# A change to a kernel

A Trainium2 kernel in raw Bass. Each change is traced through the code before it is run; then its result is given, and at the end why.

## The reference

~~~python
import numpy as np
import jax
import jax.numpy as jnp
def _softmax(x, axis=-1):
    return jax.nn.softmax(x, axis=axis)
def _gelu(x):
    return jax.nn.gelu(x, approximate=True)
def _silu(x):
    return jax.nn.silu(x)
def _sigmoid(x):
    return jax.nn.sigmoid(x)
def _layernorm(x, axis=-1, eps=1e-05):
    m = jnp.mean(x, axis=axis, keepdims=True)
    v = jnp.var(x, axis=axis, keepdims=True)
    return (x - m) / jnp.sqrt(v + eps)
def _scatter_add(tgt, idx, src, axis=0):
    return tgt.at[idx].add(src)
def _segment_sum(src, seg, n):
    return jax.ops.segment_sum(src, seg, n)
kernel_name = 'mk_gnn_ffn_d1_gnn_r8_071fa7'
def setup_inputs(seed: int=0):
    np.random.seed(seed)
    _w = jnp.asarray
    def _rec_inputs():
        import jax
        import jax.numpy as jnp
        _gk = jax.random.key(seed)
        x = -0.0003713 + 1 * jax.random.normal(jax.random.fold_in(_gk, 1), (6250, 256), jnp.float32)
        src = jax.random.randint(jax.random.fold_in(_gk, 2), (100000,), 0, 6250, jnp.int32)
        dst = jnp.minimum((6250 * jax.random.uniform(jax.random.fold_in(_gk, 3), (100000,)) ** 2.0).astype(jnp.int32), 49999)
        _o = jnp.argsort(dst, stable=True)
        src = src[_o]
        dst = dst[_o]
        edge_attr_96 = -4.21973e-05 + 0.999841 * jax.random.normal(jax.random.fold_in(_gk, 12), (100000, 96), jnp.float32)
        return (x, src, dst, edge_attr_96)
    x, src, dst, edge_attr_96 = _rec_inputs()
    def _L0_gnn_setup():
        import jax, jax.numpy as jnp
        import numpy as np
        N_NODES = 6250
        N_EDGES = 100000
        EDGE_F = 96
        NODE_F = 256
        GLOB_F = 64
        HIDDEN = 1024
        N_GRAPHS = 8
        MLP_IN = NODE_F + 3 * EDGE_F + GLOB_F
        key = jax.random.key(seed)
        ks = jax.random.split(key, 9)
        x = jax.random.normal(ks[0], (N_NODES, NODE_F), dtype=jnp.float32)
        edge_attr = jax.random.normal(ks[1], (N_EDGES, EDGE_F), dtype=jnp.float32)
        u = jax.random.normal(ks[2], (N_GRAPHS, GLOB_F), dtype=jnp.float32)
        W1 = jax.random.normal(ks[3], (MLP_IN, HIDDEN), dtype=jnp.float32) * (1.0 / np.sqrt(MLP_IN))
        b1 = jax.random.normal(ks[4], (HIDDEN,), dtype=jnp.float32) * 0.01
        W2 = jax.random.normal(ks[5], (HIDDEN, NODE_F), dtype=jnp.float32) * (1.0 / np.sqrt(HIDDEN))
        b2 = jax.random.normal(ks[6], (NODE_F,), dtype=jnp.float32) * 0.01
        edge_index = jax.random.randint(ks[7], (2, N_EDGES), 0, N_NODES, dtype=jnp.int64 if jax.config.jax_enable_x64 else jnp.int32)
        batch = jnp.sort(jax.random.randint(ks[8], (N_NODES,), 0, N_GRAPHS, dtype=jnp.int32))
        return {'x': x, 'edge_attr': edge_attr, 'u': u, 'W1': W1, 'b1': b1, 'W2': W2, 'b2': b2, 'edge_index': edge_index, 'batch': batch}
    _L0_gnn_all = _L0_gnn_setup()
    _L0_gnn_in = {k: v for k, v in _L0_gnn_all.items() if k in ('u', 'W1', 'b1', 'W2', 'b2')}
    del _L0_gnn_all
    def _L0_ffn_setup():
        import jax, jax.numpy as jnp
        import numpy as np
        B, S, H, F, E, K = (8, 512, 256, 512, 16, 2)
        EPS = 1e-05
        key = jax.random.key(seed)
        ks = jax.random.split(key, 9)
        sc = 0.02
        return {'x': jax.random.normal(ks[0], (B, S, H), dtype=jnp.float32), 'gate_w': jax.random.normal(ks[1], (H, E), dtype=jnp.float32) * sc, 'gate_b': jnp.zeros((E,), dtype=jnp.float32), 'w1': jax.random.normal(ks[2], (E, H, F), dtype=jnp.float32) * sc, 'b1': jnp.zeros((E, F), dtype=jnp.float32), 'w2': jax.random.normal(ks[3], (E, F, H), dtype=jnp.float32) * sc, 'b2': jnp.zeros((E, H), dtype=jnp.float32), 'gamma': jnp.ones((H,), dtype=jnp.float32), 'beta': jnp.zeros((H,), dtype=jnp.float32)}
    _L0_ffn_all = _L0_ffn_setup()
    _L0_ffn_in = {k: v for k, v in _L0_ffn_all.items() if k in ('gate_w', 'gate_b', 'w1', 'b1', 'w2', 'b2', 'gamma', 'beta')}
    del _L0_ffn_all
    return {'x': x, 'src': src, 'dst': dst, 'edge_attr_96': edge_attr_96, 'L0_gnn_u': _L0_gnn_in['u'], 'L0_gnn_W1': _L0_gnn_in['W1'], 'L0_gnn_b1': _L0_gnn_in['b1'], 'L0_gnn_W2': _L0_gnn_in['W2'], 'L0_gnn_b2': _L0_gnn_in['b2'], 'L0_ffn_gate_w': _L0_ffn_in['gate_w'], 'L0_ffn_gate_b': _L0_ffn_in['gate_b'], 'L0_ffn_w1': _L0_ffn_in['w1'], 'L0_ffn_b1': _L0_ffn_in['b1'], 'L0_ffn_w2': _L0_ffn_in['w2'], 'L0_ffn_b2': _L0_ffn_in['b2'], 'L0_ffn_gamma': _L0_ffn_in['gamma'], 'L0_ffn_beta': _L0_ffn_in['beta']}
def reference(x, src, dst, edge_attr_96, L0_gnn_u, L0_gnn_W1, L0_gnn_b1, L0_gnn_W2, L0_gnn_b2, L0_ffn_gate_w, L0_ffn_gate_b, L0_ffn_w1, L0_ffn_b1, L0_ffn_w2, L0_ffn_b2, L0_ffn_gamma, L0_ffn_beta):
    import jax
    import jax.numpy as jnp
    def _L0_gnn_ref(x, edge_attr, u, W1, b1, W2, b2, edge_index, batch):
        import jax, jax.numpy as jnp
        import numpy as np
        N_NODES = 6250
        N_EDGES = 100000
        EDGE_F = 96
        NODE_F = 256
        GLOB_F = 64
        HIDDEN = 1024
        N_GRAPHS = 8
        MLP_IN = NODE_F + 3 * EDGE_F + GLOB_F
        col = edge_index[1]
        n = x.shape[0]
        out1 = jax.ops.segment_sum(edge_attr, col, num_segments=n)
        cnt = jax.ops.segment_sum(jnp.ones((edge_attr.shape[0], 1), edge_attr.dtype), col, num_segments=n)
        out2 = jax.ops.segment_max(edge_attr, col, num_segments=n)
        out2 = jnp.where(cnt > 0, out2, jnp.zeros_like(out2))
        out3 = out1 / jnp.maximum(cnt, 1.0)
        h = jnp.concatenate([x, out1, out2, out3, u[batch]], axis=1)
        h = jax.nn.relu(h @ W1 + b1) @ W2 + b2
        return h + x
    def _L0_ffn_ref(x, gate_w, gate_b, w1, b1, w2, b2, gamma, beta):
        import jax, jax.numpy as jnp
        import numpy as np
        B, S, H, F, E, K = (8, 512, 256, 512, 16, 2)
        EPS = 1e-05
        gate_logits = x @ gate_w + gate_b
        topk_vals, topk_idx = jax.lax.top_k(gate_logits, K)
        topk_w = jax.nn.softmax(topk_vals, axis=-1)
        h = jax.nn.relu(jnp.einsum('bsh,ehf->bsef', x, w1) + b1)
        expert_out = jnp.einsum('bsef,efh->bseh', h, w2) + b2
        sel = jnp.take_along_axis(expert_out, topk_idx[:, :, :, None], axis=2)
        moe = jnp.sum(topk_w[..., None] * sel, axis=2)
        y = x + moe
        mu = jnp.mean(y, axis=-1, keepdims=True)
        var = jnp.var(y, axis=-1, keepdims=True)
        return (y - mu) / jnp.sqrt(var + EPS) * gamma + beta
    edge_index = jnp.stack([src, dst])
    batch0 = jnp.zeros((6250,), jnp.int32)
    x = x + _L0_gnn_ref(_layernorm(x, axis=-1), edge_attr_96, L0_gnn_u, L0_gnn_W1, L0_gnn_b1, L0_gnn_W2, L0_gnn_b2, edge_index, batch0)
    x = x + _L0_ffn_ref(_layernorm(x, axis=-1)[None], L0_ffn_gate_w, L0_ffn_gate_b, L0_ffn_w1, L0_ffn_b1, L0_ffn_w2, L0_ffn_b2, L0_ffn_gamma, L0_ffn_beta)[0]
    return x
_drawn_inputs = setup_inputs
def setup_inputs(seed=0):
    import zlib
    import numpy as np
    out = dict(_drawn_inputs(seed))
    spreads = {'L0_ffn_gate_b': (0.0, 0.384),
     'L0_ffn_b1': (0.0, 0.8),
     'L0_ffn_b2': (0.0, 0.367),
     'L0_ffn_gamma': (1.0, 0.2),
     'L0_ffn_beta': (0.0, 0.274)}
    factors = {'L0_gnn_b1': 8.0, 'L0_gnn_b2': 8.0, 'L0_ffn_w1': 3.094}
    for name, (base, spread) in spreads.items():
        noise = np.random.default_rng([zlib.crc32(name.encode()), seed]).standard_normal(out[name].shape)
        drawn = base * np.exp(spread * noise) if base else spread * noise
        out[name] = jnp.asarray(drawn.astype(out[name].dtype))
    for name, factor in factors.items():
        out[name] = (out[name] * factor).astype(out[name].dtype)
    return out
~~~

## The kernel

This version passes the check below. Parts that the changes do not touch are left out, as marked.

~~~python
from contextlib import ExitStack
import concourse.bass as bass
from concourse import mybir
ALU = mybir.AluOpType
ACT = mybir.ActivationFunctionType
AX_X = mybir.AxisListType.X
F32 = mybir.dt.float32
I32 = mybir.dt.int32
U32 = mybir.dt.uint32
P = 128
FMAX = 3.4028234663852886e38
EPS = 1e-5
ROUND = 12582912.0
class Area:
    def __init__(self, mem, lo, hi):
        self.mem, self.at, self.hi = mem, lo, hi
    def take(self, *shape, parts=P, dt=F32):
        n = 1
        for s in shape:
            n *= s
        assert self.at + n <= self.hi, (self.at, n, self.hi)
        ap = self.mem[0:parts, self.at:self.at + n]
        self.at += n + n % 2
        if dt is not F32:
            ap = ap.bitcast(dt)
        if len(shape) > 1:
            names = [f"d{i}" for i in range(len(shape))]
            sizes = {k: v for k, v in zip(names[1:], shape[1:])}
            ap = ap.rearrange(f"p ({' '.join(names)}) -> p {' '.join(names)}", **sizes)
        return ap
class Steps:
    def __init__(self, eng, sem, base=0):
        self.eng, self.sem, self.base, self.n = eng, sem, base, 0
    def mark(self, ins):
        ins.then_inc(self.sem, 1)
        self.n += 1
        return self.n
    def wait(self, n=None):
        self.eng.wait_ge(self.sem, self.base + (self.n if n is None else n))
def in_pairs(eng, n, body, ahead=0, first=0):
    pairs = (n - ahead) // 2
    with eng.Fori(first // 2, pairs) as g:
        body(g * 2, g, 0)
        body(g * 2 + 1, g, 1)
    for i in range(2 * pairs, n):
        body(i, i // 2, i % 2)
def after(i, g, b, n=1):
    return i + n, g + (b + n) // 2, (b + n) % 2
def gnn_moe_kernel(nc, x, dst, edge_attr, u, gW1, gb1, gW2, gb2, gate_w, gate_b,
                   ew1, eb1, ew2, eb2, gamma, beta, out):
    N, D = x.shape
    E, EF = edge_attr.shape
    GF = u.shape[1]
    HID = gW1.shape[1]
    NX, _, FF = ew1.shape
    NT = 125
    TILES = N // NT
    MACROS = TILES // 2
    M = 2 * NT
    DC, HC, FC = D // P, HID // P, FF // P
    T = 80
    PIECES = E // T
    CHUNKS = -(-PIECES // P)
    FULL = CHUNKS - 1
# ... lines 65 to 73 stand in the diff
    LAG = 14
    OB = 5
    EJ = NX * TILES
    HID_U = D + 3 * EF
    LINKS = [(lo, min(lo + 512, CHUNKS * P)) for lo in range(0, CHUNKS * P, 512)]
    assert TILES * NT == N and PIECES * T == E and ROWS * ROWE == E and TILES % SB == 0
# ... lines 80 to 86 stand in the diff
    ys_d = nc.dram_tensor("expert_rows", [SLOT_TILES * P, D], F32).ap()
    def by_macro(t):
        return t.rearrange("(i a p) d -> i p a d", a=2, p=NT)
    def by_tile(t):
        return t.rearrange("(i p) d -> i p d", p=NT)
    dst2 = dst.rearrange("(r c) -> r c", c=ROWE)
    dst_rows = dst.rearrange("(q t) -> q t", t=T)
    edges_q = edge_attr.rearrange("(q t) f -> q t f", t=T)
    sum_q = s_sum.rearrange("(q t) f -> q t f", t=T)
    max_q = s_max.rearrange("(q t) f -> q t f", t=T)
    with ExitStack() as ctx:
# ... lines 98 to 104 stand in the diff
        k = Area(mem, 0, KEPT)
        ident = k.take(P)
# ... lines 107 to 113 stand in the diff
        cbias = k.take(HC)
        b2bc = k.take(2, D, parts=NT)
# ... lines 116 to 121 left out
        node = k.take(TILES, parts=NT)
        firsts, inrow, endn, startn, has, cp, cb, rch, tA, tB = (k.take(TILES, parts=NT) for _ in range(10))
# ... lines 124 to 133 stand in the diff
        gatei = k.take(MACROS, parts=1, dt=I32)
        posU = k.take(2, TILES, parts=NT, dt=U32)
        slotU = k.take(SLOT_TILES, dt=U32)
# ... lines 137 to 155 left out
        Lx = [a.take(2, D, parts=NT) for _ in range(2)]
        Ln = [a.take(2, D, parts=NT) for _ in range(2)]
        Lg = [a.take(2, D, parts=NT) for _ in range(2)]
        Lb = [a.take(2, D, parts=NT) for _ in range(2)]
# ... lines 160 to 171 stand in the diff
        GC = [a.take(2, 2 * EF, parts=NT) for _ in range(2)]
        IXn = [a.take(2, 2, parts=NT, dt=U32) for _ in range(2)]
        CS = [a.take(2, EF, parts=NT) for _ in range(2)]
        diff, take_c, take_p = (a.take(2, EF, parts=NT) for _ in range(3))
        RAW = [a.take(2, 2, EF, parts=NT) for _ in range(2)]
        NB = [a.take(2, 3, EF, parts=NT) for _ in range(2)]
# ... lines 178 to 188 stand in the diff
        a = Area(mem, WORK, WORK_END)
        rowI = a.take(ROWS, parts=1, dt=I32)
        rowF = a.take(ROWS, parts=1)
# ... lines 192 to 202 stand in the diff
        a = Area(mem, KEPT, X2T_AT)
        Oa, Ob, Rk, ioe = (a.take(TILES, NX, parts=NT) for _ in range(4))
# ... lines 205 to 231 left out
        def bank(n, lo=0, hi=512, parts=P):
            return ps[0:parts, n * 512 + lo:n * 512 + hi]
# ... lines 234 to 248 stand in the diff
        st_sum = sem("sum_stored")
        st_max = [sem(f"max_stored{i}") for i in range(2)]
        st_car = [sem(f"carry_stored{i}") for i in range(2)]
        chunk_done = sem("chunk_in_dram")
        gathered = [sem(f"gathered{i}") for i in range(2)]
        diffed, picked = sem("diffed"), sem("picked")
        pick_step = sem("pick_step")
# ... lines 256 to 262 stand in the diff
        x2_st = [sem(f"x2_rows_stored{i}") for i in range(2)]
        x2_rows, x2_stored, x2_turned, x2_out, logits, logits_out, eb2_loaded = sem("x2_rows"), sem("x2_stored"), sem("x2_turned"), sem("x2_turned_out"), sem("logits"), sem("logits_out"), sem("eb2_loaded")
# ... lines 265 to 273 left out
        pos_copied, er_read = sem("pos_copied"), sem("combine_rows_read")
# ... lines 275 to 277 left out
        c_step, c_var, c_sd, c_nm, c_norm, c_last, c_out = (sem(f"combine_{n}") for n in ("step", "var", "sd", "shift", "norm", "last", "out"))
# ... lines 279 to 281 left out
        def hold(eng, sem, value):
            eng.wait_ge(sem, value)
            eng.sem_inc(passed, 1)
# ... lines 285 to 292 left out
        def _(sp):
            sp.dma_start(Dst[:, 0:FULL, :], dst_rows[0:FULL * P, :].rearrange("(s p) t -> p s t", p=P)).then_inc(ld_dst, 16)
            sp.dma_start(Dst[0:LASTP, FULL, :], dst_rows[FULL * P:PIECES, :]).then_inc(ld_dst, 16)
            sp.dma_start(Eb[0][:], edges_q[0:P]).then_inc(e_got[0], 16)
            sp.dma_start(rowI, dst2[:, 0:1].rearrange("r o -> o r"), allow_slow_non_contiguous=True).then_inc(ld_dst, 16)
            sp.dma_start(tailI, dst_rows[:, T - 1:T].rearrange("r o -> o r"), allow_slow_non_contiguous=True).then_inc(ld_dst, 16)
            sp.dma_start(Eb[1][:], edges_q[P:2 * P]).then_inc(e_got[1], 16)
            def edge_chunk(s, g, b):
# ... lines 301 to 310 left out
                sp.sem_inc(chunk_done, 1)
                if not isinstance(s, int) or s + 2 < CHUNKS:
                    more = LASTP if isinstance(s, int) and s + 2 == FULL else P
                    sp.dma_start(Eb[b][0:more], edges_q[bass.ds((s + 2) * P, more)]).then_inc(e_got[b], 16)
# ... lines 315 to 319 left out
                expert_weights(e)
# ... lines 321 to 328 stand in the diff
                sp.dma_start(by_macro(x1b_d)[bass.ds(i, 1)], Lb[b]).then_inc(x1b_stored[b], 16)
                sp.wait_ge(x2_rows, i + 1)
# ... lines 331 to 338 stand in the diff
            sp.wait_ge(x1b_stored[0], (MACROS - MACROS // 2 + 1) * 16)
            sp.wait_ge(x1b_stored[1], (MACROS // 2 + 1) * 16)
            sp.wait_ge(x2_st[0], (MACROS - MACROS // 2 + 1) * 16)
            sp.wait_ge(x2_st[1], (MACROS // 2 + 1) * 16)
            sp.sem_inc(x2_stored, 1)
# ... lines 344 to 353 left out
            sp.sem_inc(ys_all, 1)
# ... lines 355 to 369 left out
        def _(pool):
# ... lines 371 to 385 left out
            pool.affine_select(out=upper, in_=upper, compare_op=ALU.is_gt, fill=0.0, base=0,
                               pattern=[[1, NT]], channel_multiplier=-1)
            pool.affine_select(out=shift, in_=shift, compare_op=ALU.not_equal, fill=1.0, base=1,
# ... lines 389 to 402 stand in the diff
            s1.mark(pool.tensor_scalar(rstd, dev2, 1.0 / D, EPS, ALU.mult, ALU.add))
            s1.wait()
# ... lines 405 to 412 stand in the diff
                pool.tensor_copy(IXn[b], IX[:, bass.ds(2 * i, 2), :]).then_inc(ix_copied, 1)
                pool.wait_ge(ix_copied, i + 1)
                hold(pool, chunk_done, level * LEVEL)
                for lv in range(1, LEVELS + 1):
                    edges, pieces = min(E, lv * LEVEL * P * T), min(PIECES, lv * LEVEL * P)
                    with pool.If(level == lv):
                        for a in range(2):
                            last, before = (bass.IndirectOffsetOnAxis(IXn[b][:, a, n:n + 1], 0) for n in range(2))
# ... lines 421 to 427 stand in the diff
                pool.wait_ge(joined, i + 1)
# ... lines 429 to 432 left out
                pool.tensor_tensor(take_p, GM[b], take_p, ALU.mult).then_inc(picked, 1)
                pool.wait_ge(picked, i + 1)
                pool.tensor_tensor(RAW[b][:, :, 1, :], take_c, take_p, ALU.add).then_inc(joined, 1)
# ... lines 436 to 438 left out
            pool.sem_inc(joined, 1)
# ... lines 440 to 443 left out
            def slot_rows(i, g, b):
# ... lines 445 to 447 left out
                pool.indirect_dma_start(out=XG[b], out_offset=None, in_=x2_d,
                                        in_offset=bass.IndirectOffsetOnAxis(slot_now[b], 0)).then_inc(xg_got[b], 16)
            in_pairs(pool, SLOT_TILES, slot_rows)
            pool.wait_ge(ys_all, 1)
            def expert_rows(i, g, b):
# ... lines 453 to 455 left out
                for m in range(CB):
                    for kk in range(2):
                        pool.indirect_dma_start(out=ER[b][:, kk, m, :], out_offset=None, in_=ys_d,
                                                in_offset=bass.IndirectOffsetOnAxis(pos_now[b][:, kk, m:m + 1], 0)).then_inc(er_got[b], 16)
            in_pairs(pool, TILES // CB, expert_rows)
        @block.scalar
# ... lines 462 to 515 stand in the diff
                    act.activation(CS[b][:, a, :], GC[b][:, a, 0:EF], ACT.Identity, scale=cp[:, bass.ds(2 * i + a, 1)])
                hold(act, diffed, i + 1)
                for a in range(2):
                    act.activation(take_p[:, a, :], diff[:, a, :], ACT.Sign, scale=cp[:, bass.ds(2 * i + a, 1)]).then_inc(pick_step, 1)
# ... lines 520 to 522 left out
                act.activation(take_p, take_c, ACT.Identity, bias=ones[0:NT, 0:1], scale=-1.0).then_inc(carried, 1)
            def mask_rows(i, g, b):
                act.wait_ge(joined, i + 2)
# ... lines 526 to 531 stand in the diff
                act.wait_ge(turned, i + 3)
                act.activation(XT[b], bank(0, 0, DC * M).rearrange("p (c n) -> p c n", c=DC), ACT.Identity)
                act.activation(AT[b][:, 0:2, :], bank(1, 0, 2 * M, EF).rearrange("p (s n) -> p s n", s=2), ACT.Identity)
                act.activation(AT[b][:, 2, :], bank(2, 0, M, EF), ACT.Identity).then_inc(turned_out, 1)
            def relu(i, g, hc):
                act.wait_ge(h_psum, i * HC + hc + 1)
                if hc == 0:
                    act.wait_ge(g_psum, 2 * i + 2)
                act.activation(H[:, hc, :], bank(3 + hc % 2, 0, M), ACT.Relu, bias=cbias[:, hc:hc + 1]).then_inc(h_ready, 1)
            def root(r, b):
                act.wait_ge(var2_ready, r + 1)
                act.activation(sd_now[b], mvt2[b][:, :, 1], ACT.Sqrt, bias=epsc[0:NT]).then_inc(sd2_ready, 1)
            def take_x2(r, b):
                act.wait_ge(x2_turned, r + 3)
                act.wait_ge(logits, r + 1)
                act.activation(x2T[b], bank(7, 0, DC * M).rearrange("p (c n) -> p c n", c=DC), ACT.Identity).then_inc(x2_out, 1)
            def take_logits(r, b):
                act.wait_ge(logits, r + 3)
                act.activation(Lo[:, bass.ds(2 * r, 2), :], bank(7, 0, 2 * NX, NT).rearrange("p (a e) -> p a e", a=2),
                               ACT.Identity).then_inc(logits_out, 1)
            def gnn_step(i, g, b, route_too=True):
                more = not isinstance(i, int) or i + 1 < MACROS
# ... lines 554 to 562 left out
                if route_too:
                    take_logits(r, 0)
# ... lines 565 to 583 stand in the diff
            in_pairs(act, LAG, lambda i, g, b: gnn_step(i, g, b, route_too=False))
# ... lines 585 to 595 left out
            def expert_relu(i, g, b):
# ... lines 597 to 599 left out
                for c in range(FC):
                    ins = act.activation(hT[b][:, c, :], bank(4 + b, c * P, (c + 1) * P), ACT.Relu,
                                         bias=eb1c[:, bass.ds(e, 1), c])
                ins.then_inc(h2_ready, 1)
            in_pairs(act, SLOT_TILES, expert_relu)
            def combine_norm(i, g, b):
                act.wait_ge(c_var, i + 1)
                act.activation(sdc[b], mvc[b][:, :, 1], ACT.Sqrt, bias=epsc[0:NT]).then_inc(c_sd, 1)
                act.wait_ge(c_nm, i + 1)
                act.wait_ge(c_last, i + 1)
# ... lines 610 to 614 left out
        def _(pe):
            for sm, n in ((turned, 2), (turned_out, 1), (h_ready, 2), (g_psum, 2), (g_out, 1), (logits, 2), (x2_out, 1), (logits_out, 1),
                          (hot_used, 2), (x2_turned, 2), (xt_psum, 2), (xt_ready, 2), (h1_ready, 2), (h2_ready, 2), (y_psum, 2), (y_ready, 2)):
                pe.sem_inc(sm, n)
            pe.wait_ge(consts, 1)
            pe.wait_ge(heads_f, 1)
            pe.matmul(bank(0, 0, ROWS, NT), ones[0:1, 0:NT], rowF, start=True, stop=True).then_inc(bc_firsts, 1)
# ... lines 622 to 631 left out
            pe.matmul(bank(5, 1, TILES, NT), corner, endn[:, 0:TILES - 1], start=False, stop=True).then_inc(starts_psum, 1)
# ... lines 633 to 643 left out
            def layer1(i, g, b, between=None):
                pe.wait_ge(turned_out, i + 2)
                for hc in range(HC):
                    pe.wait_ge(h_ready, i * HC + hc + 1)
# ... lines 648 to 655 left out
            def layer2(i, g, b, between=None):
                pe.wait_ge(h_ready, i * HC + HC + 2)
# ... lines 658 to 710 left out
            pe.matmul(slots, zeros[0:NT, 0:P], ones[0:NT, 0:SLOT_TILES], start=False, stop=True).then_inc(slots_psum, 1)
# ... lines 712 to 751 left out
            turn_slots(1, 0, 1)
            expert1(0, 0, 0)
# ... lines 754 to 760 stand in the diff
                dve.sem_inc(sm, 16)
            st = Steps(dve, dve_setup)
# ... lines 763 to 784 left out
            def edges(s, g, b):
                parts = LASTP if isinstance(s, int) and s == FULL else P
                now = bass.ds(s, 1)
                dve.wait_ge(e_got[b], (g + 1) * 16)
                dve.wait_ge(st_sum, (s + 1) * 16)
                for f in range(EF):
                    ins = dve.tensor_tensor_scan(out=Sb[0:parts, :, f], data0=Kk[0:parts, now, :].rearrange("p o t -> p (o t)"), data1=Eb[b][0:parts, :, f],
                                                 initial=0.0, op0=ALU.mult, op1=ALU.add)
                ins.then_inc(sum_scanned, 1)
                for f in range(EF):
                    ins = dve.tensor_tensor_scan(out=Eb[b][0:parts, :, f], data0=Kx[0:parts, now, :].rearrange("p o t -> p (o t)"), data1=Eb[b][0:parts, :, f],
                                                 initial=-FMAX, op0=ALU.min, op1=ALU.max)
                ins.then_inc(max_scanned, 1)
                dve.wait_ge(sum_scanned, s + 1)
                dve.wait_ge(max_scanned, s + 1)
                s1 = Steps(dve, carry_step, s * 22)
                for n, rows in enumerate((Sb, Eb[b])):
                    for q in range(4):
                        s1.mark(dve.transpose(CT[b][32 * n:32 * n + 32, :, 32 * q:32 * q + 32],
                                              rows[32 * q:32 * q + 32, T - 1, :].rearrange("p (b c) -> p b c", b=3)))
                s1.wait()
                for n, (mask, o0, o1) in enumerate(((L[0:32], ALU.mult, ALU.add), (L[32:64], ALU.min, ALU.max))):
                    for r in range(3):
                        s1.mark(dve.tensor_tensor_scan(out=CT[b][32 * n:32 * n + 32, r, :], data0=mask[:, bass.ds(s * P, P)], data1=CT[b][32 * n:32 * n + 32, r, :],
                                                       initial=CT[1 - b][32 * n:32 * n + 32, r, P - 1:P], op0=o0, op1=o1))
                s1.wait()
                for n in range(2):
                    for q in range(4):
                        s1.mark(dve.transpose(CR[b][32 * q:32 * q + 32, n, :].rearrange("p (b c) -> p b c", b=3),
                                              CT[b][32 * n:32 * n + 32, :, 32 * q:32 * q + 32]))
                s1.wait()
                assert s1.n == 22
                dve.sem_inc(carry_ready, 1)
# ... lines 818 to 820 left out
            dve.sem_inc(dve_search, 1)
            with dve.Fori(0, TILES) as j:
                dve.wait_ge(dve_search, j + 1)
                dve.scalar_tensor_tensor(out=junk[:, 0:ROWS], in0=bank(0, 0, ROWS, NT), scalar=node[:, bass.ds(j, 1)],
                                         in1=ones[0:NT, 0:ROWS], op0=ALU.is_le, op1=ALU.mult,
                                         accum_out=firsts[:, bass.ds(j, 1)]).then_inc(dve_search, 1)
            dve.wait_ge(dve_search, TILES + 1)
# ... lines 828 to 841 stand in the diff
            op(dve.tensor_tensor(tA, endn, startn, ALU.subtract))
            op(dve.tensor_scalar(has, tA, 1.0, None, ALU.min))
# ... lines 844 to 862 left out
            dve.sem_inc(index_ready, 1)
# ... lines 864 to 873 stand in the diff
                s1.mark(dve.tensor_tensor(Lg[b], Lg[b], Ln[b], ALU.add))
                s1.wait()
                s1.mark(dve.tensor_tensor(Lg[b], Lg[b], Lx[b], ALU.add))
                s1.wait()
                for a in range(2):
                    s1.mark(dve.bn_stats(stat[2 * b + a], Lg[b][:, a, :]))
                dve.tensor_tensor(Lb[b], Lg[b], betabc, ALU.add).then_inc(x1b_ready, 1)
                hold(dve, ln_step, i * 7 + s1.n)
                for a in range(2):
                    s1.mark(dve.bn_aggr(mvt2[b][:, a, :], stat[2 * b + a]))
                s1.wait()
                dve.sem_inc(var2_ready, 1)
                assert s1.n == 7
            def norm2_write(i, g, b):
                dve.wait_ge(sd2_ready, i + 1)
                dve.reciprocal(rs_now[b], sd_now[b]).then_inc(rs2_ready, 1)
                dve.wait_ge(rs2_ready, i + 1)
# ... lines 891 to 897 left out
                dve.sem_inc(ln_read, 1)
# ... lines 899 to 909 left out
            dve.wait_ge(chunk_done, CHUNKS)
# ... lines 911 to 915 left out
            dve.wait_ge(logits_out, MACROS + 1)
# ... lines 917 to 927 left out
            dve.tensor_tensor(both.rearrange("p e j -> p j e"), Oa, Ob, ALU.add).then_inc(prefix_in, 1)
# ... lines 929 to 958 left out
            for kk in range(2):
                def hi_rows(n, g, b, kk=kk):
                    dve.wait_ge(hot_used, n + 1 + kk * (TILES // OB))
                    dve.tensor_tensor(OL[b], spread(numbers[0:NT], 1, OB), spread(loq[:, kk, bass.ds(n * OB, OB)], 2, P), ALU.is_equal)
                    for m in range(OB):
                        j = bass.ds(n * OB + m, 1)
                        ins = dve.scalar_tensor_tensor(out=OH[b][:, m, :], in0=numbers[0:NT, 0:SLOT_TILES], scalar=hiq[:, kk, j],
# ... lines 966 to 969 left out
            dve.tensor_copy(slotU, bank(0, 0, SLOT_TILES)).then_inc(slots_ready, 1)
# ... lines 971 to 974 left out
            dve.sem_inc(dve_free, 1)
            def take_slots(i, g, b):
                dve.wait_ge(xt_psum, i + 3)
                dve.tensor_copy(XgT[b].rearrange("p c n -> p (c n)"), bank(b, 0, DC * P)).then_inc(xt_ready, 1)
            def take_hidden(i, g, b):
                dve.wait_ge(h1_psum, i + 1)
                dve.tensor_copy(hraw[b], bank(2 + b)).then_inc(h1_ready, 1)
            def take_y(i, g, b):
# ... lines 983 to 985 left out
                dve.tensor_tensor(YO[b], bank(6 + b, 0, D), eb2bc[:, bass.ds(e, 1), :].rearrange("p o d -> p (o d)"), ALU.add).then_inc(y_ready, 1)
# ... lines 987 to 997 left out
            def combine(i, g, b):
# ... lines 999 to 1006 left out
                dve.sem_inc(er_read, 1)
# ... lines 1008 to 1013 left out
                dve.sem_inc(c_var, 1)
# ... lines 1015 to 1019 left out
                dve.sem_inc(c_nm, 1)
                assert s1.n == 4 * CB + 2
            def finish(i, g, b):
                dve.wait_ge(c_norm, i + 1)
                dve.wait_ge(out_stored[b], (g + 1) * 16)
                dve.tensor_tensor(Y4[b], Y3[b], spread(gammabc, 1, CB), ALU.mult).then_inc(c_last, 1)
                dve.wait_ge(c_last, i + 3)
# ... lines 1027 to 1054 left out
~~~

## The check

Each version is built for the chip and then run in the instruction-level simulator with its race detector on. The run must end, and the outputs must be finite and agree with the reference within bounds. A version can fail by a data race, a semaphore race, a deadlock, NaN or inf, wrong values, a read of memory that it has not written, or a refusal by the build. The simulator fills memory that was never written with NaN and refuses most reads of bytes that still belong to an earlier tile. The race detector takes semaphore waits and drains, with what follows from them, as order. Queue order serves between TensorE's matmuls and transposes, except in the row-tile case below; on another engine it does not order a compute instruction's write after an earlier compute instruction's read, whatever the distance. It also counts as data races, when nothing orders them, two engines on one PSUM bank and 32-partition quadrant, reads included; two matmuls from different row tiles of one tiling mode into one bank and quadrant; and two Pool instructions in which different Q7 cores both read or both write the same 16 partitions, the cores being counted from each operand's start partition. A wait on an engine's compute instruction covers its earlier compute instructions. Most reads of SBUF or PSUM bytes last written under another tensor's name are refused, padding included.

## Change 1, to the kernel above

~~~diff
--- before.py
+++ after.py
@@ -65,9 +65,10 @@
     LASTP = PIECES - FULL * P
     LEVEL = 1
     LEVELS = CHUNKS // LEVEL
-    ROWS = 250
+    ROWS = 500
     ROWE = E // ROWS
-    SB = 5
+    SB = TILES // 2
+    XB = 10
     SLOT_TILES = (2 * N - NX) // P + NX
     EW = DC * FF + FC * D
     CB = 5
@@ -80,7 +81,6 @@
     s_sum = nc.dram_tensor("run_sum", [E, EF], F32).ap()
     s_max = nc.dram_tensor("run_max", [E, EF], F32).ap()
     carry = nc.dram_tensor("piece_carry", [PIECES, 2 * EF], F32).ap()
-    xln_d = nc.dram_tensor("x_normed", [N, D], F32).ap()
     gnn_d = nc.dram_tensor("gnn_out", [N, D], F32).ap()
     x2_d = nc.dram_tensor("x2_normed", [N, D], F32).ap()
     x1b_d = nc.dram_tensor("x1_plus_beta", [N, D], F32).ap()
@@ -98,7 +98,7 @@
         def sem(name):
             return ctx.enter_context(nc.semaphore(name))
         TOTAL = 53200
-        KEPT = 5000
+        KEPT = 5160
         mem = ctx.enter_context(nc.sbuf_tensor("mem", [P, TOTAL], F32))
         A1 = KEPT + 3 * T * EF
         ROUTE_END = 18400
@@ -107,7 +107,7 @@
         upper = k.take(NT, parts=NT)
         shift = k.take(NT, parts=NT)
         corner = k.take(NT, parts=NT)
-        ones = k.take(ROWE)
+        ones = k.take(ROWS)
         zeros = k.take(P)
         numbers = k.take(P)
         b1col = k.take(HC)
@@ -124,10 +124,9 @@
         wsel = k.take(2, TILES, parts=NT)
         IX = k.take(TILES, 2, parts=NT, dt=U32)
         rowU = k.take(TILES, parts=NT, dt=U32)
-        row_now = [k.take(1, parts=NT, dt=U32) for _ in range(SB)]
         rstd, nmr, rpow = (k.take(TILES, parts=NT) for _ in range(3))
         stat = [k.take(6, parts=NT) for _ in range(4)]
-        sum_now = [k.take(2, parts=NT) for _ in range(2)]
+        sum_now = [k.take(XB, parts=NT) for _ in range(2)]
         nmean, dev2 = (k.take(TILES, parts=NT) for _ in range(2))
         Lo = k.take(TILES, NX, parts=NT)
         gatef = k.take(MACROS, parts=1)
@@ -160,12 +159,14 @@
         X2T_AT = ROUTE_END - 2 * (DC * M + 2 * D)
         EARLY = (LN2 - ROUTE_END) // EW
         a = Area(mem, A1, TOTAL)
+        W_AT = a.at
         W1x = a.take(DC, HID)
         W1a = a.take(3, HID, parts=EF)
+        W2 = a.take(HC, D)
         W1u = a.take(HID, parts=GF)
         u0 = a.take(1, parts=GF)
-        W2 = a.take(HC, D)
         WORK = a.at
+        XR = [a.take(2, D, parts=NT) for _ in range(2)]
         XN = [a.take(2, D, parts=NT) for _ in range(2)]
         GM = [a.take(2, EF, parts=NT) for _ in range(2)]
         GS = [a.take(2, EF, parts=NT) for _ in range(2)]
@@ -178,11 +179,11 @@
         XT = [a.take(DC, M) for _ in range(2)]
         AT = [a.take(3, M, parts=EF) for _ in range(2)]
         H = a.take(HC, M)
-        GO = [a.take(2, D, parts=NT) for _ in range(2)]
+        GO = a.take(2, D, parts=NT)
         WORK_END = a.at
         Dst = a.take(CHUNKS, T, dt=I32)
         Kk = a.take(CHUNKS, T)
-        Kx = a.take(CHUNKS, T)
+        Kx = Dst.bitcast(F32)
         L = a.take(CHUNKS * P, parts=64)
         CT = [a.take(3, P, parts=64) for _ in range(2)]
         CR = [a.take(2, EF) for _ in range(2)]
@@ -192,11 +193,11 @@
         tailI = a.take(PIECES, parts=1, dt=I32)
         tailF = a.take(PIECES, parts=1)
         Lrow = a.take(CHUNKS * P, parts=1)
-        SR = [a.take(ROWE, parts=NT, dt=I32) for _ in range(SB)]
+        SR = a.take(SB, ROWE, parts=NT, dt=I32)
+        junk = a.take(ROWS, parts=NT)
+        a = Area(mem, W_AT, WORK)
+        XA = [a.take(XB, D, parts=NT) for _ in range(2)]
         dropped = [a.take(D, parts=NT) for _ in range(2)]
-        XA = [a.take(2, D, parts=NT) for _ in range(2)]
-        XO = [a.take(2, D, parts=NT) for _ in range(2)]
-        junk = a.take(ROWE, parts=NT)
         a = Area(mem, X2T_AT, ROUTE_END)
         x2T = [a.take(DC, M) for _ in range(2)]
         X2now = [a.take(2, D, parts=NT) for _ in range(2)]
@@ -234,15 +235,12 @@
         ld_dst, ld_par, consts, consts_step = sem("ld_dst"), sem("ld_par"), sem("consts_ready"), sem("consts_step")
         dve_setup, dve_search, dve_counts = sem("dve_setup"), sem("firsts_counted"), sem("rows_counted")
         bc_firsts, bc_tails, heads_f, tails_f = sem("firsts_spread"), sem("tails_spread"), sem("firsts_float"), sem("tails_float")
-        rows_ready, row_copied, row_read = sem("rows_ready"), sem("row_copied"), sem("row_read")
-        row_got = [sem(f"row_got{i}") for i in range(SB)]
+        rows_ready, row_read = sem("rows_ready"), sem("row_read")
+        row_got = sem("rows_got")
         ends_ready, starts_psum, index_ready = sem("ends_ready"), sem("starts_psum"), sem("index_ready")
         cbias_psum, cbias_ready = sem("cbias_psum"), sem("cbias_ready")
-        xb_got = [sem(f"x_again_got{i}") for i in range(2)]
         stats_step, var_ready, norm1_step, rstd_ready = sem("moments_step"), sem("deviations_ready"), sem("norm1_step"), sem("rstd_ready")
         xa_got = [sem(f"xa_got{i}") for i in range(2)]
-        xo_ready = sem("xo_ready")
-        xo_stored = [sem(f"xo_stored{i}") for i in range(2)]
         setup_done = sem("setup_done")
         e_got = [sem(f"edges_got{i}") for i in range(2)]
         sum_scanned, max_scanned, carry_step, carry_ready = sem("sum_scanned"), sem("max_scanned"), sem("carry_step"), sem("carry_ready")
@@ -256,7 +254,7 @@
         ix_copied, carried, joined, node_rows = sem("ix_copied"), sem("carried"), sem("joined"), sem("node_rows")
         turned, turned_out = sem("turned"), sem("turned_out")
         h_psum, h_ready, g_psum, g_out = sem("h_psum"), sem("h_ready"), sem("g_psum"), sem("g_out")
-        go_stored = [sem(f"gnn_rows_stored{i}") for i in range(2)]
+        go_stored = sem("gnn_rows_stored")
         ln_got = [sem(f"norm2_rows_got{i}") for i in range(2)]
         ln_read, ln_step, x1b_ready = sem("norm2_rows_read"), sem("norm2_step"), sem("x1b_ready")
         x1b_stored = [sem(f"x1b_stored{i}") for i in range(2)]
@@ -321,8 +319,7 @@
             def norm2_rows(i, g, b):
                 sp.wait_ge(ln_read, i + 1)
                 sp.dma_start(Lx[b], by_macro(x)[bass.ds(i, 1)]).then_inc(ln_got[b], 16)
-                sp.dma_start(Ln[b], by_macro(xln_d)[bass.ds(i, 1)]).then_inc(ln_got[b], 16)
-                sp.wait_ge(go_stored[b], (g + 2) * 16)
+                sp.wait_ge(go_stored, (i + 2) * 16)
                 sp.dma_start(Lg[b], by_macro(gnn_d)[bass.ds(i, 1)]).then_inc(ln_got[b], 16)
             def norm2_load_and_store(i, g, b):
                 sp.wait_ge(x1b_ready, i + 1)
@@ -331,8 +328,6 @@
                 sp.dma_start(by_macro(x2_d)[bass.ds(i, 1)], X2now[b]).then_inc(x2_st[b], 16)
                 if not isinstance(i, int) or i + 2 < MACROS:
                     norm2_rows(*after(i, g, b, 2))
-            sp.wait_ge(xo_stored[0], (MACROS - MACROS // 2 + 1) * 16)
-            sp.wait_ge(xo_stored[1], (MACROS // 2 + 1) * 16)
             norm2_rows(0, 0, 0)
             norm2_rows(1, 0, 1)
             in_pairs(sp, MACROS, norm2_load_and_store, ahead=2)
@@ -389,14 +384,6 @@
                                pattern=[[-1, NT]], channel_multiplier=1)
             pool.affine_select(out=corner, in_=corner, compare_op=ALU.not_equal, fill=1.0, base=-(NT - 1),
                                pattern=[[-1000, NT]], channel_multiplier=1).then_inc(consts, 1)
-            pool.wait_ge(rows_ready, 1)
-            with pool.Fori(0, TILES // SB) as g:
-                for b in range(SB):
-                    hold(pool, row_read, g * SB + b + 1)
-                    pool.tensor_copy(row_now[b], rowU[:, bass.ds(g * SB + b, 1)]).then_inc(row_copied, 1)
-                    hold(pool, row_copied, g * SB + b + 1)
-                    pool.indirect_dma_start(out=SR[b], out_offset=None, in_=dst2,
-                                            in_offset=bass.IndirectOffsetOnAxis(row_now[b], 0)).then_inc(row_got[b], 16)
             s1 = Steps(pool, norm1_step)
             pool.wait_ge(var_ready, 1)
             s1.mark(pool.memset(rpow, -0.5))
@@ -405,8 +392,15 @@
             s1.mark(pool.tensor_tensor(rstd, rstd, rpow, ALU.pow))
             s1.wait()
             pool.tensor_tensor(nmr, nmean, rstd, ALU.mult).then_inc(rstd_ready, 1)
+            pool.wait_ge(rows_ready, 1)
+            for half in range(2):
+                if half:
+                    pool.wait_ge(row_read, SB + 1)
+                for m in range(SB):
+                    pool.indirect_dma_start(out=SR[:, m, :], out_offset=None, in_=dst2,
+                                            in_offset=bass.IndirectOffsetOnAxis(rowU[:, half * SB + m:half * SB + m + 1], 0)).then_inc(row_got, 16)
             pool.wait_ge(index_ready, 1)
-            pool.wait_ge(setup_done, 2)
+            pool.wait_ge(setup_done, 1)
             def gather(i, g, b):
                 level = pool.value_load(gatei[0:1, bass.ds(i, 1)], min_val=1, max_val=LEVELS)
                 hold(pool, turned, i + 1)
@@ -421,7 +415,7 @@
                             pool.indirect_dma_start(out=GM[b][:, a, :], out_offset=None, in_=s_max[0:edges], in_offset=last).then_inc(gathered[b], 16)
                             pool.indirect_dma_start(out=GS[b][:, a, :], out_offset=None, in_=s_sum[0:edges], in_offset=last).then_inc(gathered[b], 16)
                             pool.indirect_dma_start(out=GC[b][:, a, :], out_offset=None, in_=carry[0:pieces], in_offset=before).then_inc(gathered[b], 16)
-                pool.dma_start(XN[b], by_macro(xln_d)[bass.ds(i, 1)]).then_inc(gathered[b], 16)
+                pool.dma_start(XR[b], by_macro(x)[bass.ds(i, 1)]).then_inc(gathered[b], 16)
             def join(i, g, b):
                 before = GC[b][:, :, EF:2 * EF]
                 pool.wait_ge(gathered[b], (g + 1) * 7 * 16)
@@ -462,54 +456,37 @@
         def _(act):
             def param(dst_ap, src, slow=False):
                 act.dma_start(dst_ap, src, allow_slow_non_contiguous=slow).then_inc(ld_par, 16)
+            for b in range(2):
+                act.dma_start(XA[b], x.rearrange("(i a p) d -> i p a d", a=XB, p=NT)[b:b + 1]).then_inc(xa_got[b], 16)
             param(W1u, gW1[HID_U:HID_U + GF, :])
             param(u0, u[0:1, :].rearrange("o g -> g o"), slow=True)
             param(b1col, gb1.rearrange("(c p) -> p c", p=P), slow=True)
-            param(W1x, gW1[0:D, :].rearrange("(c p) h -> p c h", p=P))
-            param(W1a, gW1[D:D + 3 * EF, :].rearrange("(s f) h -> f s h", f=EF))
-            param(W2, gW2.rearrange("(c p) d -> p c d", p=P))
             param(b2bc, spread(row(gb2, NT), 1, 2))
             param(betabc, spread(row(beta, NT), 1, 2))
             param(gammabc, row(gamma, NT))
             param(gwt, gate_w.rearrange("(c p) e -> p c e", p=P))
             param(gbbc, row(gate_b, NT))
             param(eb1c, eb1.rearrange("e (c p) -> p e c", p=P), slow=True)
-            for sm in (xo_stored[0], xo_stored[1], go_stored[0], go_stored[1]):
-                act.sem_inc(sm, 16)
-            for b in range(2):
-                act.dma_start(XA[b], by_macro(x)[b:b + 1]).then_inc(xa_got[b], 16)
-            def moments(i, g, b):
-                s1 = Steps(act, stats_step, i * 5)
-                act.wait_ge(xa_got[b], (g + 1) * 16)
-                for a in range(2):
-                    s1.mark(act.activation(dropped[a], XA[b][:, a, :], ACT.Identity, scale=-1.0 / D, accum_out=sum_now[b][:, a:a + 1]))
-                hold(act, stats_step, i * 5 + 2)
-                for a in range(2):
-                    s1.mark(act.activation(dropped[a], XA[b][:, a, :], ACT.Square, bias=sum_now[b][:, a:a + 1], accum_out=dev2[:, bass.ds(2 * i + a, 1)]))
-                s1.mark(act.activation(nmean[:, bass.ds(2 * i, 2)], sum_now[b], ACT.Identity))
+            act.sem_inc(go_stored, 16)
+            def moments(i, b, more):
+                s1 = Steps(act, stats_step, i * (2 * XB + 1))
+                act.wait_ge(xa_got[b], (i // 2 + 1) * 16)
+                for a in range(XB):
+                    s1.mark(act.activation(dropped[a % 2], XA[b][:, a, :], ACT.Identity, scale=-1.0 / D, accum_out=sum_now[b][:, a:a + 1]))
+                    act.wait_ge(stats_step, s1.base + s1.n - (a < XB - 1))
+                for a in range(XB):
+                    s1.mark(act.activation(dropped[a % 2], XA[b][:, a, :], ACT.Square, bias=sum_now[b][:, a:a + 1], accum_out=dev2[:, XB * i + a:XB * i + a + 1]))
+                    act.wait_ge(stats_step, s1.base + s1.n - (a < XB - 1))
+                s1.mark(act.activation(nmean[:, XB * i:XB * i + XB], sum_now[b], ACT.Identity))
                 s1.wait()
-                if not isinstance(i, int) or i + 2 < MACROS:
-                    act.dma_start(XA[b], by_macro(x)[bass.ds(i + 2, 1)]).then_inc(xa_got[b], 16)
-            in_pairs(act, MACROS, moments, ahead=2)
-            act.wait_ge(stats_step, 5 * MACROS)
+                if more:
+                    act.dma_start(XA[b], x.rearrange("(i a p) d -> i p a d", a=XB, p=NT)[i + 2:i + 3]).then_inc(xa_got[b], 16)
+            for i in range(TILES // XB):
+                moments(i, i % 2, i + 2 < TILES // XB)
             act.sem_inc(var_ready, 1)
-            for b in range(2):
-                act.dma_start(XA[b], by_macro(x)[b:b + 1]).then_inc(xb_got[b], 16)
-            act.wait_ge(rstd_ready, 1)
-            def norm1(i, g, b):
-                act.wait_ge(xb_got[b], (g + 1) * 16)
-                act.wait_ge(xo_stored[b], (g + 1) * 16)
-                for a in range(2):
-                    act.activation(XO[b][:, a, :], XA[b][:, a, :], ACT.Identity, bias=nmr[:, bass.ds(2 * i + a, 1)],
-                                   scale=rstd[:, bass.ds(2 * i + a, 1)]).then_inc(xo_ready, 1)
-                act.wait_ge(xo_ready, 2 * i + 2)
-                act.dma_start(by_macro(xln_d)[bass.ds(i, 1)], XO[b]).then_inc(xo_stored[b], 16)
-                if not isinstance(i, int) or i + 2 < MACROS:
-                    act.dma_start(XA[b], by_macro(x)[bass.ds(i + 2, 1)]).then_inc(xb_got[b], 16)
-            in_pairs(act, MACROS, norm1, ahead=2)
-            act.wait_ge(xo_stored[0], (MACROS - MACROS // 2 + 1) * 16)
-            act.wait_ge(xo_stored[1], (MACROS // 2 + 1) * 16)
-            act.sem_inc(setup_done, 1)
+            param(W1x, gW1[0:D, :].rearrange("(c p) h -> p c h", p=P))
+            param(W1a, gW1[D:D + 3 * EF, :].rearrange("(s f) h -> f s h", f=EF))
+            param(W2, gW2.rearrange("(c p) d -> p c d", p=P))
             def carry_in(i, g, b):
                 act.wait_ge(gathered[b], (g + 1) * 7 * 16)
                 for a in range(2):
@@ -526,6 +503,7 @@
                 for a in range(2):
                     j = bass.ds(2 * i + a, 1)
                     act.activation(NB[b][:, a, 0:2, :], RAW[b][:, a, :, :], ACT.Identity, scale=has[:, j])
+                    act.activation(XN[b][:, a, :], XR[b][:, a, :], ACT.Identity, bias=nmr[:, j], scale=rstd[:, j])
                     ins = act.activation(NB[b][:, a, 2, :], RAW[b][:, a, 0, :], ACT.Identity, scale=rch[:, j])
                 ins.then_inc(node_rows, 1)
             def take_turned(i, g, b):
@@ -565,19 +543,20 @@
                     root(r + 2, 0)
                 if more:
                     take_turned(*after(i, g, b))
-                act.wait_ge(go_stored[b], (g + 1) * 16)
+                act.wait_ge(go_stored, (i + 1) * 16)
                 for a in range(2):
                     act.wait_ge(g_psum, 2 * i + a + 3)
-                    ins = act.activation(GO[b][:, a, :], bank(5 + a, 0, D, NT), ACT.Identity)
+                    ins = act.activation(GO[:, a, :], bank(5 + a, 0, D, NT), ACT.Identity)
                     if route_too and a == 0:
                         take_x2(r + 1, 1)
                 ins.then_inc(g_out, 1)
                 act.wait_ge(g_out, i + 2)
-                act.dma_start(by_macro(gnn_d)[bass.ds(i, 1)], GO[b]).then_inc(go_stored[b], 16)
+                act.dma_start(by_macro(gnn_d)[bass.ds(i, 1)], GO).then_inc(go_stored, 16)
                 if route_too:
                     take_logits(r + 1, 1)
                     root(r + 3, 1)
             act.wait_ge(cbias_ready, 1)
+            act.wait_ge(rstd_ready, 1)
             carry_in(0, 0, 0)
             mask_rows(0, 0, 0)
             take_turned(0, 0, 0)
@@ -754,7 +733,7 @@
             in_pairs(pe, SLOT_TILES, expert_step, ahead=2)
         @block.vector
         def _(dve):
-            for sm, n in ((row_read, SB), (ln_read, 2), (er_read, 2), (c_last, 2)):
+            for sm, n in ((row_read, 1), (ln_read, 2), (er_read, 2), (c_last, 2)):
                 dve.sem_inc(sm, n)
             for sm in (x1b_stored[0], x1b_stored[1], yo_stored[0], yo_stored[1], out_stored[0], out_stored[1],
                        x2_st[0], x2_st[1], st_sum):
@@ -828,14 +807,17 @@
             op(dve.tensor_scalar(firsts, firsts, 1.0, 0.0, ALU.subtract, ALU.max))
             dve.tensor_copy(rowU, firsts).then_inc(rows_ready, 1)
             edges(1, 0, 1)
-            with dve.Fori(0, TILES // SB) as g:
-                for b in range(SB):
-                    dve.wait_ge(row_got[b], (g + 1) * 16)
-                    dve.wait_ge(row_read, g * SB + b + SB)
-                    dve.scalar_tensor_tensor(out=junk, in0=SR[b], scalar=node[:, bass.ds(g * SB + b, 1)],
-                                             in1=ones[0:NT], op0=ALU.is_le, op1=ALU.mult,
-                                             accum_out=inrow[:, bass.ds(g * SB + b, 1)]).then_inc(row_read, 1)
-            dve.wait_ge(row_read, TILES + SB)
+            def in_row(half):
+                dve.wait_ge(row_got, (half + 1) * SB * 16)
+                with dve.Fori(0, SB) as m:
+                    dve.wait_ge(row_read, m + half * SB + 1)
+                    dve.scalar_tensor_tensor(out=junk[:, 0:ROWE], in0=SR[:, bass.ds(m, 1), :].rearrange("p o e -> p (o e)"), scalar=node[:, bass.ds(half * SB + m, 1)],
+                                             in1=ones[0:NT, 0:ROWE], op0=ALU.is_le, op1=ALU.mult,
+                                             accum_out=inrow[:, bass.ds(half * SB + m, 1)]).then_inc(row_read, 1)
+            in_row(0)
+            edges(2, 1, 0)
+            in_row(1)
+            dve.wait_ge(row_read, TILES + 1)
             dve.scalar_tensor_tensor(out=endn, in0=firsts, scalar=float(ROWE), in1=inrow, op0=ALU.mult, op1=ALU.add).then_inc(ends_ready, 1)
             dve.wait_ge(starts_psum, 1)
             op(dve.tensor_copy(startn, bank(5, 0, TILES, NT)))
@@ -864,10 +846,11 @@
             dve.wait_ge(cbias_psum, 1)
             dve.tensor_tensor(cbias, bank(4, 0, HC), b1col, ALU.add).then_inc(cbias_ready, 1)
             dve.sem_inc(setup_done, 1)
-            in_pairs(dve, CHUNKS, edges, ahead=2, first=2)
+            edges(3, 1, 1)
+            in_pairs(dve, CHUNKS, edges, ahead=2, first=4)
             def norm2(i, g, b):
                 s1 = Steps(dve, ln_step, i * 7)
-                dve.wait_ge(ln_got[b], (g + 1) * 48)
+                dve.wait_ge(ln_got[b], (g + 1) * 32)
                 dve.wait_ge(x1b_stored[b], (g + 1) * 16)
                 s1.mark(dve.tensor_tensor(Lg[b], Lg[b], b2bc, ALU.add))
                 s1.wait()
~~~

### Trace

1. Hunks in order.
- Constants: `ROWS` 250→500, so `ROWE` 400→200; `SB` 5→25; `XB = 10`.
- DRAM `xln_d` removed.
- `KEPT` 5000→5160; `ones` widened to `ROWS`; `row_now` removed; `sum_now` widened to `XB`.
- W area reordered; `XR` added; `GO` single; `Kx = Dst.bitcast(F32)`.
- Setup overlays: `SR` one block of 25x200; `XA` and `dropped` moved over the weights; `XO` gone.
- Semaphores: `row_got` and `go_stored` become single; `row_copied`, `xb_got`, `xo_*` removed.
- SP: the `Ln[b]` load is removed; the `go_stored` wait becomes `(i + 2) * 16`; the `xo_stored` waits are removed.
- Pool: rstd comes before the row gathers; the gathers are unrolled in two halves; the `setup_done` wait falls from 2 to 1; `XR` is loaded from `x`.
- ACT: `moments` works by tens; `norm1` is removed; W1x, W1a and W2 load later; `XN` is computed in `mask_rows`; one `GO`.
- DVE: `row_read` starts at 1; `in_row` in two halves; edges 2 and 3 are hoisted; the `ln_got` wait goes from 48 to 32 per trip.

2. Space. KEPT grows by 100 (`ones`) + 16 (`sum_now`) − 10 (`row_now`, five padded to 2) = 106 words, against 160 allowed. A1 = 5160 + 23040 = 28200. Weights: 2048+3072+2048+1024+2 = 8194, so WORK = 36394. WORK contents: 1024+1024+384+384+768+8+384+576+768+1152+1000+1500+2000+512 = 11484, so WORK_END = 47878. Then 800+800+1280+768+384 = 4032 gives 51910 words, 1290 words (5160 bytes) below 53200. Setup in WORK: 500+500+1250+1250+1280+5000+500 = 10280 ≤ 11484. `XA` plus `dropped` = 5120+512 = 5632 ≤ 8194. Everything fits.

3. Does the new `XA` overlay collide with parameters loaded early? `XA` covers words 0–5119 of the area (W1x, W1a) and `dropped` covers 5120–5631 (start of W2). W1u begins at 7168, so its early load is clear. The loads of W1x, W1a and W2 are issued after the last `s1.wait()`, at 4·21+21 = 105, which covers every ACT read of both `XA` buffers. Closed.

4. `moments`, trip i=0: the first loop marks a=0 and waits 0, then a=1 and waits 1, so a=2 reuses `dropped[0]` only once a=0 has finished; a=9 waits 10. The squares read `sum_now` after that. a=9 of the second loop waits 20, and nmean is step 21. Trip i=2: base 42, `xa_got[0]` ≥ 32, one reload before it. Trip i=4: `XB * i + a` reaches 49. The view `(i a p)` makes tile 10i+a, which agrees with `by_macro`. Only ACT increments `stats_step`, so no wait is ambiguous.

5. Row gathers. Half 0 raises `row_got` to 25·16 = 400 and DVE waits 400. Pool's second half waits `row_read` ≥ 26 = 1 + 25, so `SR` is overwritten only after all 25 reads, and no second-half increment can meet the first wait. The m=0 trip of half 1 waits 26, the last trip 50, and the final wait 51 matches `TILES + 1`. `junk[:, 0:ROWE]` has width 200 and the search uses 500 of `bank(0, 0, ROWS, NT)`, within 512 fp32. `ROWE` also scales `endn`, consistently. The count holds.

6. Does Pool's new order wait in a circle? It waits `var_ready` from ACT, whose `moments` needs only its own loads. DVE reaches `edges(2, 1, 0)` after the first `in_row`; it needs `e_got[0]` ≥ 32 and `st_sum` ≥ 48, from SP's chunks 0 and 1, whose scans are already done. `edges(3, 1, 1)` follows, then Fori 2..3 gives s=4..7 and the tail 8, 9: each of ten chunks once. No cycle appears in the printed lines.

7. `setup_done` at 1: is WORK still in use when Pool starts to gather? ACT's setup buffers are now outside WORK. DVE's increment comes after `row_read` 51 and `starts_psum`, so `SR`, `junk` and `rowF` are finished. It closes.

8. `Kx` on `Dst`: the lines that form Kk and Kx are left out, so whether `Dst` is read after Kx is first written cannot be seen. No finding is drawn from it.

9. `XR`/`XN`. `gather` waits `hold(pool, turned, i + 1)`; `turned` starts at 2, so macro i−2 has been turned before `XR[b]` is reloaded. ACT's `XN` write stands before the last activation, which carries `node_rows`, and ACT waits `rstd_ready` once before `carry_in(0, 0, 0)`. `gathered` still counts 7 transfers. PE's own wait before it turns `XN` is left out; `NB` is written in the same block and needs the same wait.

10. `GO`: start 16, trip 0 waits 16, trip 1 waits 32, trip 24 waits 400. SP for macro i waits (i+2)·16, which is the store of macro i. Single buffer, ordered.

11. Who now writes `Ln`? The removed SP line was `sp.dma_start(Ln[b], by_macro(xln_d)...)`, and the DVE wait fell to 32, matching the two remaining loads `Lx` and `Lg`. DVE nevertheless still executes `s1.mark(dve.tensor_tensor(Lg[b], Lg[b], Ln[b], ALU.add))`, which is a context line of the last hunk. Could a new writer stand elsewhere? ACT writes `XN`, not `Ln`; no added line names `Ln`, and the omitted lines are the same as those of a version in which this DMA supplied the value. The normalised-x residual of `return h + x` is therefore never supplied.

12. What do those bytes hold? `Lx` to `Lb` are taken in an area whose opening line is left out. `EARLY = (LN2 - ROUTE_END) // EW` puts LN2 above 18400, and the span KEPT..A1 is exactly 3·T·EF words, the size of `Eb[0]`, `Eb[1]` and `Sb`. If the LN buffers lie there, `Ln` holds finite edge scans, with values under the same tensor name `mem`. Earlier full chunks wrote all 128 partitions, so NaN would not be met. If instead the area were untouched, the read would be of unwritten memory; the names point away from that.

13. Would the error survive? `Lg` goes to `bn_stats`, then to the x2 rows, the routing and `x1_plus_beta`, hence to the output. Replacing a unit-variance row by prefix sums or maxima changes every element well beyond rounding. DVE wrote those scans and waited `sum_scanned` and `max_scanned`, so the stale read is ordered and is no race.

14. Weighing: spaces, counts and the new overlays close. The certain fault is the `Ln` addend without a writer. Stale finite data makes wrong values the likeliest first failure; an unwritten read or NaN comes second, and a race through the unseen `Kx` or `XN` lines comes after that. The forecast is a completed run whose output disagrees with the reference.

Verdict before the run: it gives wrong values (chance of passing: 4 in 100).

### Result

The version gave wrong values.

~~~text
output 0 (6250, 256): relative error 9.945e-01 (under 2e-2 is asked for); farthest at (886, 216): 11.380400657653809 for -8.782411575317383
~~~

## Trying a fix

Step 11 found this fault: `Ln` has no writer, so `Lg` takes stale words and (886, 216) shows 11.38 for -8.78, relative error 0.9945. The repair rebuilds `Ln` from the loaded `Lx` with `rstd` and `nmr`, without restoring `xln_d` or its transfer.

~~~diff
--- before.py
+++ after.py
@@ -852,4 +852,7 @@
                 s1 = Steps(dve, ln_step, i * 7)
                 dve.wait_ge(ln_got[b], (g + 1) * 32)
+                for a in range(2):
+                    j = bass.ds(2 * i + a, 1)
+                    dve.tensor_scalar(Ln[b][:, a, :], Lx[b][:, a, :], rstd[:, j], nmr[:, j], ALU.mult, ALU.add)
                 dve.wait_ge(x1b_stored[b], (g + 1) * 16)
                 s1.mark(dve.tensor_tensor(Lg[b], Lg[b], b2bc, ALU.add))
~~~

`Lx * rstd + nmr` is the missing normalised row. The first marked addition follows both writes, so its wait covers them and seven steps remain. `ln_got` follows `go_stored`, whose store follows ACT's `rstd_ready` wait; it also follows `ln_read`, so reuse is ordered. No space is added. The remaining risk is a second value error, likely only in left-out lines such as those forming `Kx`. Chance of passing: 88 in 100.

The patched version passed the check.

The run confirms the missing writer as the fault and shows no second one under the check; the patched version was not run on a chip. The patch cures the fault and gives up no part of the change: `xln_d` stays gone and the step count stays 7. The run does not show which stale words `Ln` held.

## Why change 1 failed

The rule is the code's own: each addend that differs from trip to trip and is held in a buffer that the trips reuse needs a writer in every trip, with a wait or an explicit drain between the write and the add. Before the change the second of each trip's three transfers supplied this one, and `dve.wait_ge(ln_got[b], (g + 1) * 48)` covered it.

A chip would be harmed too, since the instruction adds whatever the bytes hold; not run.

The trace in hindsight. Step 11 decided it, but it errs on one point: the addition of `Ln[b]` is not a context line of the last hunk. It is a printed line of the kernel, just below the lines that this hunk covers. The result settles that neither NaN nor a refused read came first, as steps 12 and 14 expected. Step 12's placement of `Ln` over the edge buffers rests on a left-out `Area` line and stays likely only.

Steps 8 and 9 left `Kx` on `Dst` and PE's wait for `XN` open on omitted lines. The patch touches neither, and the patched version passed, so neither was a second fault under the check.

To carry over. When a change removes a DRAM intermediate and recomputes it in place, list every buffer that was loaded from it and find the new writer of each that is still read; lowering the wait count to fit the remaining loads hides the consumer that still reads the old buffer.
